# Attention and LN pipeline: retimed row-work turns, key-sum denominators and deviation jobs, with the early FFN weight fetches issued from the ACT queue

A Trainium2 kernel in raw Bass, reviewed for correctness before it was run.

## The reference

~~~python
import numpy as np
import jax
import jax.numpy as jnp
def _softmax(x, axis=-1):
    return jax.nn.softmax(x, axis=axis)
def _gelu(x):
    return jax.nn.gelu(x, approximate=True)
def _silu(x):
    return jax.nn.silu(x)
def _sigmoid(x):
    return jax.nn.sigmoid(x)
def _layernorm(x, axis=-1, eps=1e-05):
    m = jnp.mean(x, axis=axis, keepdims=True)
    v = jnp.var(x, axis=axis, keepdims=True)
    return (x - m) / jnp.sqrt(v + eps)
def _scatter_add(tgt, idx, src, axis=0):
    return tgt.at[idx].add(src)
def _segment_sum(src, seg, n):
    return jax.ops.segment_sum(src, seg, n)
kernel_name = 'mk_sandwich_d1_jaxref_r4_4a7449'
def setup_inputs(seed: int=0):
    np.random.seed(seed)
    _w = jnp.asarray
    def _L0_attn_setup():
        import jax, jax.numpy as jnp
        import numpy as np
        import math
        HIDDEN = 512
        NUM_HEADS = 16
        HEAD_SIZE = HIDDEN // NUM_HEADS
        BATCH = 2
        SEQ = 512
        key = jax.random.key(seed)
        k_x, k_wq, k_bq, k_wo, k_bo = jax.random.split(key, 5)
        scale_in = 1.0 / math.sqrt(HIDDEN)
        return {'x': jax.random.normal(k_x, (BATCH, SEQ, HIDDEN), dtype=jnp.float32), 'Wqkv': jax.random.normal(k_wq, (HIDDEN, 3 * HIDDEN), dtype=jnp.float32) * scale_in, 'bqkv': jax.random.normal(k_bq, (3 * HIDDEN,), dtype=jnp.float32) * 0.01, 'Wo': jax.random.normal(k_wo, (HIDDEN, HIDDEN), dtype=jnp.float32) * scale_in, 'bo': jax.random.normal(k_bo, (HIDDEN,), dtype=jnp.float32) * 0.01}
    _L0_attn_in = _L0_attn_setup()
    def _L0_ffn_setup():
        import jax, jax.numpy as jnp
        import numpy as np
        ZERO_POINT = 128.0
        def _dequant(wq, scale):
            return (wq.astype(jnp.float32) - ZERO_POINT) * scale[:, None]
        key = jax.random.key(seed)
        ks = jax.random.split(key, 7)
        H, I = (512, 2048)
        B, S = (2, 512)
        hidden_state = jax.random.normal(ks[0], (B, S, H), dtype=jnp.float32)
        gate_w = jax.random.randint(ks[1], (I, H), 0, 64, dtype=jnp.int32)
        up_w = jax.random.randint(ks[2], (I, H), 0, 64, dtype=jnp.int32)
        down_w = jax.random.randint(ks[3], (H, I), 0, 64, dtype=jnp.int32)
        gate_scale = jax.random.uniform(ks[4], (I,), dtype=jnp.float32) * 0.02
        up_scale = jax.random.uniform(ks[5], (I,), dtype=jnp.float32) * 0.02
        down_scale = jax.random.uniform(ks[6], (H,), dtype=jnp.float32) * 0.02
        return {'hidden_state': hidden_state, 'gate_w': gate_w, 'gate_scale': gate_scale, 'up_w': up_w, 'up_scale': up_scale, 'down_w': down_w, 'down_scale': down_scale}
    _L0_ffn_in = _L0_ffn_setup()
    _d = {'L0_attn_x': _L0_attn_in['x'], 'L0_attn_Wqkv': _L0_attn_in['Wqkv'], 'L0_attn_bqkv': _L0_attn_in['bqkv'], 'L0_attn_Wo': _L0_attn_in['Wo'], 'L0_attn_bo': _L0_attn_in['bo'], 'L0_ffn_gate_w': _L0_ffn_in['gate_w'], 'L0_ffn_gate_scale': _L0_ffn_in['gate_scale'], 'L0_ffn_up_w': _L0_ffn_in['up_w'], 'L0_ffn_up_scale': _L0_ffn_in['up_scale'], 'L0_ffn_down_w': _L0_ffn_in['down_w'], 'L0_ffn_down_scale': _L0_ffn_in['down_scale']}
    _x0 = _d['L0_attn_x']
    _d['L0_attn_x'] = jax.random.normal(jax.random.fold_in(jax.random.key(seed), 1), (4, 1024, 512), dtype=_x0.dtype)
    del _x0
    return _d
def reference(L0_attn_x, L0_attn_Wqkv, L0_attn_bqkv, L0_attn_Wo, L0_attn_bo, L0_ffn_gate_w, L0_ffn_gate_scale, L0_ffn_up_w, L0_ffn_up_scale, L0_ffn_down_w, L0_ffn_down_scale):
    def _L0_attn_ref(x, Wqkv, bqkv, Wo, bo):
        import jax, jax.numpy as jnp
        import numpy as np
        import math
        HIDDEN = 512
        NUM_HEADS = 16
        HEAD_SIZE = HIDDEN // NUM_HEADS
        BATCH = 2
        SEQ = 512
        b, s, _ = x.shape
        kqv = x @ Wqkv + bqkv
        kqv = kqv.reshape(b, s, 3, NUM_HEADS, HEAD_SIZE)
        q = kqv[:, :, 0]
        k = kqv[:, :, 1]
        v = kqv[:, :, 2]
        scores = jnp.einsum('bsnh,btnh->bnst', k, q) / math.sqrt(HEAD_SIZE)
        ones = jnp.ones_like(scores)
        scores = jnp.triu(scores) + -10000.0 * jnp.tril(ones, k=-1)
        attn = jax.nn.softmax(scores, axis=2)
        out = jnp.einsum('bnkq,bknh->bqnh', attn, v)
        out = out.reshape(b, s, NUM_HEADS * HEAD_SIZE)
        return out @ Wo + bo
    def _L0_ffn_ref(hidden_state, gate_w, gate_scale, up_w, up_scale, down_w, down_scale):
        import jax, jax.numpy as jnp
        import numpy as np
        ZERO_POINT = 128.0
        def _dequant(wq, scale):
            return (wq.astype(jnp.float32) - ZERO_POINT) * scale[:, None]
        Wg = _dequant(gate_w, gate_scale)
        Wu = _dequant(up_w, up_scale)
        Wd = _dequant(down_w, down_scale)
        g = jnp.einsum('bsh,ih->bsi', hidden_state, Wg)
        u = jnp.einsum('bsh,ih->bsi', hidden_state, Wu)
        h = jax.nn.silu(g) * u
        return jnp.einsum('bsi,hi->bsh', h, Wd)
    x = L0_attn_x
    x = x + _layernorm(_L0_attn_ref(_layernorm(x, axis=-1), L0_attn_Wqkv, L0_attn_bqkv, L0_attn_Wo, L0_attn_bo), axis=-1)
    x = x + _layernorm(_L0_ffn_ref(_layernorm(x, axis=-1), L0_ffn_gate_w, L0_ffn_gate_scale, L0_ffn_up_w, L0_ffn_up_scale, L0_ffn_down_w, L0_ffn_down_scale), axis=-1)
    return x
_drawn_inputs = setup_inputs
def setup_inputs(seed=0):
    import zlib
    import numpy as np
    out = dict(_drawn_inputs(seed))
    spreads = {}
    factors = {}
    for name, (base, spread) in spreads.items():
        noise = np.random.default_rng([zlib.crc32(name.encode()), seed]).standard_normal(out[name].shape)
        drawn = base * np.exp(spread * noise) if base else spread * noise
        out[name] = jnp.asarray(drawn.astype(out[name].dtype))
    for name, factor in factors.items():
        out[name] = (out[name] * factor).astype(out[name].dtype)
    return out
~~~

## The kernel before

This version passed the check below.

Parts that the change does not touch are left out, as marked.

~~~python
from contextlib import ExitStack
import concourse.bass as bass
from concourse import mybir
from concourse.alu_op_type import AluOpType as ALU
F32 = mybir.dt.float32
F32R = mybir.dt.float32r
F16 = mybir.dt.float16
BF16 = mybir.dt.bfloat16
I32 = mybir.dt.int32
ACT = mybir.ActivationFunctionType
AX = mybir.AxisListType
B, S, D = 4, 1024, 512
NH, HD = 16, 32
I = 2048
EPS = 1e-5
NG = 4 * B
NT = B * S // 128
XS = 1024.0
T = 4096.0
MROW = 32768.0
HBOUND = (128.0 * D) ** 2
HMAX = 60000.0
TERMS = ((0, 0), (1, 0), (0, 1))
STEPS = [(j, kb) for j in range(2) for kb in range(4 * j + 3)]
NS = len(STEPS)
# ... lines 26 to 32 left out
FFN = [(4, c) for c in range(8)] + [(2 * m + half, c) for half in range(2) for m in range(2) for c in range(4)]
RAW = [1 if i < 8 else (i + 2) % 4 for i in range(len(FFN))]
RAW_NO = [RAW[:i + 1].count(RAW[i]) for i in range(len(FFN))]
RAW_BEFORE = [max([k for k in range(i) if RAW[k] == RAW[i]], default=None) for i in range(len(FFN))]
BY = ["act"] * 10 + ["pool"] * 10 + ["dve"] * 4
SUMS = NG - 2
def first_den(n, j):
    return 4 * j if n < SUMS else 0
def staged(kinds, items):
    n = len(kinds)
    return [[(kinds[s], items[i - s]) for s in reversed(range(n)) if 0 <= i - s < len(items)]
            for i in range(len(items) + n - 1)]
LOTS = [[(2, 0, 384, 0)], [(1, 0, 256, 0), (0, 0, 128, 256)], [(3, 0, 512, 0)], [(6, 512, 384, 0)],
        [(5, 512, 256, 0), (4, 512, 128, 256)], [(4, 0, 512, 0)], [(5, 0, 512, 0)], [(6, 0, 512, 0)],
        [(7, 0, 512, 0)], [(7, 512, 512, 0)]]
EARLY = 2
def pooled(n, s):
    return n % 4 == 2 and (s < 4 or s == NS - 1)
def diagonal(qb, k0, w):
    return k0 + w == (qb + 1) * 128
LN1 = ("ln1_stats", "ln1_norm", "ln1_turn")
LN2 = ("wo_stats", "wo_z", "residual", "norm2", "turn2")
DEV_FOR = {"ln1_norm": "ln1_stats", "wo_z": "wo_stats", "norm2": "residual"}
def with_dev(job):
    return [("dev", DEV_FOR[job[0]], job[1]), job] if job[0] in DEV_FOR else [job]
def projections(n):
    b, g = divmod(n, 4)
    out = {}
    if n + 2 < NG:
        for i, s in enumerate(((0, 2, 3, 7) if b else (1, 3, 7, 9), (0, 1, 2, 3), (1, 3, 7, 9), (1, 2, 3, 8))[g]):
            out[s] = ("qk", n + 2, i % 2, i // 2)
    if n == 0:
        for i, s in enumerate((0, 2, 5, 8)):
            out[s] = ("vproj", 4 + i)
    if b + 1 < B:
        first = 8 * b + 8 + (0, 0, 2, 7)[g]
        for i, s in enumerate(((), (7, 9), (0, 2, 4, 6, 8), (0,))[g]):
            out[s] = ("vproj", first + i)
    if g == 3:
        for i, s in enumerate((5, 7, 9)):
            out[s] = ("woproj", 8 * b + i)
    elif b > 0 and g < 2:
        for i, s in enumerate(((1, 5, 8, 9), (5,))[g]):
            out[s] = ("woproj", 8 * b - 8 + (3, 7)[g] + i)
    return out
def adding(step):
    return step < NS * SUMS and 5 <= step % NS <= 7
def row_work():
    room = {}
    for n in range(NG):
        for s, (j, kb) in enumerate(STEPS):
            room[NS * n + s] = 18 - (24 if s in (0, 3) else 10 if s == NS - EARLY else 0)
        for s, job in projections(n).items():
            room[NS * n + s] += 19 if job[0] == "qk" else 12
    cost = {"ln1_stats": 9, "ln1_turn": 7, "wo_stats": 9, "residual": 17, "turn2": 7}
    chains = []
    for n in range(NG):
        b, g = divmod(n, 4)
        chains += [(NS * n + s + 1, LN2, job[1]) for s, job in projections(n).items() if job[0] == "woproj"]
        if g == 1 and b + 1 < B:
            chains += [(NS * n + (0, 1, 2, 3, 4, 5, 6, 7)[k], LN1, 8 * b + 8 + k) for k in range(8)]
    at = {}
    untaken = 0
    def free(kind, step):
        return kind in ("ln1_turn", "turn2") and pooled(*divmod(step, NS))
    chains.sort(key=lambda c: (c[1] is LN2, c[0]))
    left = [[first, list(kinds), t] for first, kinds, t in chains]
    for step in range(NS * NG + 24):
        for chain in left:
            ready, kinds, t = chain
            if ready > step or not kinds:
                continue
            kind = kinds[0]
            if kind == "residual" and ("wo_stats", t - 2) in at and at.get(("turn2", t - 2), step) >= step:
                continue
            if kind == "residual" and adding(step):
                continue
            if kind == "ln1_stats" and t >= 10 and at.get(("ln1_norm", t - 2), step) + 2 > step:
                continue
            if kind in ("ln1_norm", "norm2") and untaken == 2 or kind in cost and not free(kind, step) and (
                    room.get(step, 99) < cost[kind]):
                continue
            untaken += {"ln1_norm": 1, "norm2": 1, "ln1_turn": -1, "turn2": -1}.get(kind, 0)
            if kind in cost and step in room and not free(kind, step):
                room[step] -= cost[kind]
            at[kind, t] = step
            chain[0] = step + 1
            kinds.pop(0)
    return at
def products_of(step, n, s):
    if step is None:
        return []
    summed = step[0] < SUMS and step[1] == 1 and step[2] < 4
    out = [] if summed else [("den",) + step]
    out.append(("num",) + step)
    if summed and step[2] > 0:
        out += [("sum",) + step + (h,) for h in (0, 2) if h == 0 or s != 7]
    return out + [("den", n, 1, 0)] * (s == NS - 1 and n < SUMS)
LAST = (124, 125, 126, 127)
def order_of_jobs():
    plan = []
    add = plan.append
    first = [[each for job in lot for each in with_dev(job)] for lot in staged(LN1, list(range(8)))]
    plan += [("load_xs", 0), ("load_xs", 1), ("load_w", 0), ("load_xs", 2), ("load_xs", 3), ("load_bias",)]
    plan += [("load_w", 1), ("load_w", 2), ("load_rows",), ("load_w", 3), ("ones_rows", 1)]
    for t in range(0, 4, 2):
        plan += [("ln1_stats", t), ("ln1_stats", t + 1), ("devs", t)]
    plan += [("ln1_norm", 0), ("ln1_norm", 1), ("ln1_stats", 4), ("ln1_stats", 5), ("devs", 4)]
    plan += [("ln1_turn", 0), ("ln1_norm", 2), ("ln1_turn", 1), ("ln1_norm", 3)]
    plan += [("ln1_stats", 6), ("ln1_stats", 7), ("devs", 6), ("square", 0)]
    plan += [("ln1_turn", 2), ("ln1_norm", 4), ("norms", 0), ("ln1_turn", 3), ("ln1_norm", 5), ("norm_max", 0), ("bias_max",)]
    plan += [("ln1_turn", 4), ("ln1_norm", 6), ("square", 1), ("ln1_turn", 5), ("ln1_norm", 7), ("norms", 1)]
    plan += [("ln1_turn", 6), ("norm_max", 1), ("ln1_turn", 7), ("inverses", 0), ("qk_scale", 0), ("split", 0)]
    plan += [("inverses", 1), ("qk_scale", 1), ("split", 1), ("square", 2), ("qk", 0, 0, 0), ("qk", 0, 1, 0)]
    plan += [("norms", 2), ("norm_max", 2), ("mjob", 0, 0), ("qk", 0, 0, 1), ("square", 3), ("mjob", 0, 1)]
    plan += [("qk", 0, 1, 1), ("inverses", 2), ("split", 2), ("mjob", 0, 2), ("ones_rows", 0), ("packs", 0)]
    fill = [("qk", 1, i % 2, i // 2) for i in range(4)] + [("vproj", t) for t in range(4)]
    for i in range(3, len(LOTS)):
        add(fill.pop(0))
        if i == 4:
            plan += [("norms", 3), ("norm_max", 3), ("load_scales",)]
        if i == 6:
            plan += [("inverses", 3), ("vo_scale",)]
        add(("mjob", 0, i))
    plan += [("mjoin", 0), ("mturn", 0)] + fill
    plan += [("packs", 1), ("load_x", 8), ("load_x", 9)] + [("mjob", 1, i) for i in range(EARLY)]
    rows = {}
    for job, step in row_work().items():
        rows.setdefault(step, []).append(job)
    pend = None
    for n in range(NG):
        b, g = divmod(n, 4)
        if n == NG - 4:
            plan += [("ffn_fetch", 0)]
        if g == 3:
            plan += [("load_xr", 8 * b), ("load_xr", 8 * b + 1)]
        if n == NG - 1:
            add(("load_x2", 0))
        ends = projections(n)
        for s, (j, kb) in enumerate(STEPS):
            here = rows.get(NS * n + s, [])
            add(("step", n, s))
            plan += [("dev", DEV_FOR[job[0]], job[1]) for job in here if job[0] in DEV_FOR]
            lot, of = (s + EARLY, n + 1) if s < NS - EARLY else (s + EARLY - NS, n + 2)
            if of < NG:
                add(("mjob", of, lot))
            plan += [job for job in here if job[0] in ("ln1_turn", "turn2")]
            if (s == 1 and n > 0) or s == 4:
                add(("halve", n if s == 4 else n - 1, 0 if s == 4 else 1))
            products = products_of(pend, n, s)
            if n < NG - 2:
                plan += products
            plan += [("score", n, j, kb, h) for h in range(4)]
            if n < NG - 2 and pend is not None and last(*pend[1:]):
                plan += [("invert",) + pend[:2], ("normalise",) + pend[:2]]
            if s == 7 and n < NG - 2:
                add(("sum",) + pend + (2,))
            if s == NS - EARLY and n + 1 < NG:
                plan += [("mjoin", n + 1), ("mturn", n + 1)]
            if n >= NG - 2:
                plan += products
                if last(*pend[1:]):
                    plan += [("invert",) + pend[:2], ("normalise",) + pend[:2]]
            plan += [job for job in here if job[0] not in ("ln1_turn", "turn2")]
            if n == 0 and s in (3, 4, 5, 6):
                add(("split_o", s - 3))
            if n == 0 and s in (7, 9):
                add(("ffn_scales", s // 8))
            if s in ends:
                add(ends[s])
            if n == NG - 3 and s == 4:
                plan += [("ffn_fetch", 8), ("ffn_fetch", 9)]
            if n == NG - 3 and s == NS - 2:
                plan += [("ffn_fetch", 10)]
            plan += [each for i in range(24) if ffn_step(i) == NS * n + s
                     for each in [("ffn_load", i)] + [("ffn_fetch", k) for k in range(24) if RAW_BEFORE[k] == i]]
            pend = (n, j, kb)
        if n + 2 < NG:
            add(("packs", n + 2))
    plan += [("den",) + pend, ("num",) + pend, ("invert",) + pend[:2], ("normalise",) + pend[:2], ("halve",) + pend[:2]]
    tail = [with_dev(job) for s in range(12) for job in rows.get(NS * NG + s, [])]
    started = max(job[1] for job in plan if job[0] == "woproj") + 1
    left = list(range(started, NT))
    for i in range(2 * len(left) + len(LN2) - 1):
        tail.append([each for k, t in enumerate(left) if 0 <= i - 2 * k <= len(LN2)
                     for each in with_dev(((("woproj",) + LN2)[i - 2 * k], t))])
    plan += [("load_x2", 1), ("load_x1", 0), ("load_x1", 1), ("load_ds",)]
    later = []
    for n in range(128):
        if 3 <= n < 3 + len(tail):
            plan += tail[n - 3]
        add(("gate_up", n))
        if 2 <= n < LAST[0] + 2:
            add(("down", n - 2))
            if (n - 2) % 16 == 15:
                for s in range(4):
                    add(("scale_out", (n - 2) // 16, s))
                    later.append(("finish", (n - 2) // 16, s))
        if later and n % 2:
            add(later.pop(0))
    assert not later
    plan += [("last_down", s, jobs) for s, jobs in ((0, LAST[:3]), (1, LAST[:3]), (0, LAST[3:]), (1, LAST[3:]), (2, LAST),
                                                    (3, LAST))]
    plan += [("scale_out", 7, s) for s in range(4)]
    plan += [("finish", 7, s) for s in range(4)]
    return plan
def ffn_step(i):
    return NS * (NG - 4) + 3 + 2 * i if i < 8 else NS * (NG - 2) - 2 + i - 8
PLAN = order_of_jobs()
def ordinals():
    seen, out = {}, {}
    for job in PLAN:
        seen[job[0]] = seen.get(job[0], 0) + 1
        out[job] = seen[job[0]]
    return out, seen
NO, TOTAL = ordinals()
STAT, DEV, SHIFT = {}, {}, {}
for job in PLAN:
    if job[0] in ("ln1_stats", "wo_stats", "residual"):
        STAT[job] = len(STAT) + 1
    elif job[0] == "dev":
        DEV[job[1:]] = len(DEV) + 1
        SHIFT[job[1:]] = len(SHIFT) + 1
    elif job[0] == "devs":
        for t in (job[1], job[1] + 1):
            DEV["ln1_stats", t] = len(DEV) + 1
            SHIFT["ln1_stats", t] = len(SHIFT) + 1
    elif job[0] == "scale_out" and job[1] == 7 or job[0] == "finish" and job[1] < 7:
        STAT["finish", job[1], job[2]] = len(STAT) + 1
        DEV["finish", job[1], job[2]] = len(DEV) + 1
        if job[1] == 7:
            SHIFT["finish", job[1], job[2]] = len(SHIFT) + 1
STAT_JOB = {no: job for job, no in STAT.items()}
NORMED = {}
for job in PLAN:
    if job[0] in ("ln1_norm", "norm2"):
        NORMED[("ln1_turn" if job[0] == "ln1_norm" else "turn2", job[1])] = len(NORMED) + 1
USE = {no: job for job, no in NORMED.items()}
ON_POOL, now = {}, None
for job in PLAN:
    if job[0] == "step":
        now = job
    elif job[0] in ("ln1_turn", "turn2"):
        ON_POOL[job] = now is not None and pooled(*now[1:])
BANK, FORMER, held = {}, {}, {}
RING, FREE, attention, feed = [0, 1, 2, 3, 4, 5], [5, 6, 7], False, False
def take(use, bank):
    BANK[use] = bank
    FORMER[use] = held.get(bank)
    held[bank] = use
for job in PLAN:
# ... lines 284 to 305 left out
    elif kind == "den":
        if job[3] == first_den(job[1], job[2]):
            FREE = [5]
# ... lines 309 to 324 left out
SMALL = {}
# ... lines 326 to 330 left out
WORK = {"ln1_stats": 9, "wo_stats": 9, "residual": 17, "ln1_turn": 7, "turn2": 7, "vproj": 8, "woproj": 8,
# ... lines 332 to 341 left out
LOT_NO = {job[1:]: NO[job] for job in PLAN if job[0] == "mjob"}
SUMMED = [i for i, (j, kb) in enumerate(STEPS) if j == 1 and kb < 4]
# ... lines 344 to 349 left out
STEP = {(n, j, kb): NS * n + i + 1 for n in range(NG) for i, (j, kb) in enumerate(STEPS)}
DIAG = {step: i + 1 for i, step in enumerate(step for step in STEP if step[2] >= 4 * step[1])}
# ... lines 352 to 362 left out
def build(nc, x, wqkv, bcols, bqkv, wo, bo, wg, wu, gs, us, wd, ds, out):
    ctx = ExitStack()
    with ctx:
# ... lines 366 to 378 left out
        ctx.enter_context(nc.sbuf_tensor("fence", [128, (end - base) // 4 - 32], F32))
        A = Map(base)
        a0 = A.at
        W = [A(f"w{p}", [128, 4, 1536], F16) for p in "hl"]
# ... lines 383 to 386 left out
        V = [V0, A("v1", [128, 8, 512], F32)]
# ... lines 388 to 394 left out
        WO = [A(f"wo{p}", [128, 4, 512], F16) for p in "hl"]
# ... lines 396 to 428 left out
        GU = Bm("gu", [128, 4, 2, I], F16)
# ... lines 430 to 432 left out
        WD = Map(a1 - 16384)("wd", [128, 16, 512], F16)
# ... lines 434 to 449 left out
        ps = ctx.enter_context(nc.psum_tensor("ps", [128, 8, 512], F32))
        NUM, DEN = ps[:, 6, :], ps[:, 7, :]
        x1d = nc.dram_tensor("x1d", (B * S, D), F32, kind="Internal").ap()
        x2d = nc.dram_tensor("x2d", (B * S, 1024), F16, kind="Internal").ap()
        xf = x.rearrange("b s d -> (b s) d")
        of = out.rearrange("b s d -> (b s) d")
        def sem(name):
            return ctx.enter_context(nc.semaphore(name))
# ... lines 458 to 496 left out
        def converted(e, jobs):
            for name in ("act", "pool", "dve"):
                if name in BY[:jobs]:
                    e.wait_ge(s_cv[name], BY[:jobs].count(name))
        def lower_half(no):
            return s_lo[(no - 1) % 2], (no - 9) // 2 + 1
        def lower_half_of_rows(e, engine, job):
            no = NORMED[job]
            k = (no - 1) % 2
            e.wait_ge(s_xh if job[0] == "ln1_turn" else s_x2h, NO[job])
            engine.tensor_tensor(xh[:, k, 1, :], xn[:, k, :], xh[:, k, 0, :], ALU.subtract).then_inc(s_lo[k], 1)
        def halves_sent(e, no):
# ... lines 509 to 526 left out
        SCALED = SMALL[("vo_scale",)]
        def raw_of_ffn(i):
            which, c = FFN[i]
            k = RAW[i]
# ... lines 531 to 536 left out
        def attention_over(e):
            e.wait_ge(s_sc, TOTAL["score"])
            e.wait_ge(s_ex, TOTAL["score"])
            e.wait_ge(s_dg, 2 * len(DIAG))
            e.wait_ge(s_num, TOTAL["num"])
        block = ctx.enter_context(nc.Block())
        @block.sync
        def _(sp):
            e = Engine(sp)
            wv = wqkv.rearrange("(c p) n -> p c n", p=128)
            def load_xr(t):
                e.wait_ge(s_wl, 16)
                if t >= 2:
                    e.wait_ge(d_o1[t % 2], 16 * (t // 2))
                    e.wait_ge(s_xn, NORMED["turn2", t - 2])
                sp.dma_start(xr[:, t % 2, :], xf[t * 128:(t + 1) * 128, :]).then_inc(d_xr[t % 2], 16)
            for job in PLAN:
# ... lines 554 to 558 left out
                elif kind == "load_x" or kind == "ln1_norm" and 8 <= a[0] < NT - 2:
                    t = a[0] if kind == "load_x" else a[0] + 2
                    if t >= 10:
                        e.wait_ge(s_xn, NORMED["ln1_turn", t - 2])
                    sp.dma_start(xin[:, t % 2, :], xf[t * 128:(t + 1) * 128, :]).then_inc(d_x[t % 2], 16)
                elif kind == "load_w":
                    m = a[0]
                    src = wv[:, :, m * 512:(m + 1) * 512] if m < 3 else wo.rearrange("(c p) n -> p c n", p=128)
                    sp.dma_start(rawof(m), src).then_inc(d_w[m], 16)
                elif kind == "load_bias":
                    sp.dma_start(braw[:], bqkv.partition_broadcast(128)).then_inc(d_bias, 16)
# ... lines 570 to 579 left out
                elif kind == "packs":
                    n = a[0]
                    i = n % 2
                    if n >= 2:
                        e.wait_ge(s_sc, NO["score", n - 2, 1, 6, 3])
                    for m, r, p in ((0, 0, 0), (0, 1, 0), (1, 0, 0), (1, 2, 0), (0, 2, 1), (1, 1, 1)):
                        e.wait_ge((s_qh, s_ql)[p], NO["qk", n, m, 1])
# ... lines 587 to 618 left out
                elif kind == "ffn_fetch":
                    i = a[0]
                    if i == 0:
                        e.wait_ge(s_xn, NORMED["ln1_turn", NT - 1])
                    if RAW[i] == 0:
                        e.wait_ge(d_p[0], packed(NG - 2))
                        e.wait_ge(s_mr, reduced(NG - 2, len(LOTS) - 1, 3))
                    if RAW[i] >= 2:
                        e.wait_ge(s_qk, TOTAL["qk"])
                        e.wait_ge(s_v, TOTAL["vproj"])
                    if RAW_BEFORE[i] is not None:
                        k = RAW_BEFORE[i]
                        e.wait_ge(s_cv[BY[k]], BY[:k + 1].count(BY[k]))
                    ra, src, _ = raw_of_ffn(i)
                    sp.dma_start(ra, src).then_inc(d_raw[RAW[i]], 16)
                elif kind == "load_x2" or kind == "gate_up" and a[0] % 16 == 15 and a[0] // 16 + 2 < 8:
                    Tt = a[0] if kind == "load_x2" else a[0] // 16 + 2
# ... lines 636 to 673 left out
        def _(pe):
# ... lines 675 to 685 left out
            for job in PLAN:
# ... lines 687 to 765 left out
                elif kind in ("den", "num"):
# ... lines 767 to 769 left out
                    if kind == "den":
# ... lines 771 to 773 left out
                        if kb < 4 * j and n < SUMS:
                            e.wait_ge(s_sum, NO["sum", n, 1, 3, 2])
                    elif kb == 0 and (n, j) != (0, 0):
                        e.wait_ge(s_at, 2 * n + j)
# ... lines 778 to 781 left out
                    for kb_, at, q0 in blocks(j, kb):
                        if kind == "num":
                            e.wait_ge(s_vw, NO["vproj", b * 8 + kb_])
                        for h in range(4):
                            e.wait_ge(s_ex, NO["score", n, j, kb, h])
                            rows = slice(32 * h, 32 * h + 32)
                            heads = ones[:] if kind == "den" else V[b % 2][:, kb_, g * 128 + 32 * h:g * 128 + 32 * h + 32]
                            mm = pe.matmul((DEN if kind == "den" else NUM)[rows, q0:512], heads,
                                           Pt[:, ks, h, at:at + 512 - q0],
                                           start=kb_ == (first_den(n, j) if kind == "den" else 0),
                                           stop=kb_ == 4 * j + 3)
                    mm.then_inc(s_den if kind == "den" else s_num, 1)
                elif kind == "gate_up":
                    n = a[0]
# ... lines 796 to 835 left out
        def _(act):
            e = Engine(act)
            def normalised(dst, src, job):
                m = (STAT[job] - 1) % 8
                e.wait_ge(s_nb, SHIFT[job])
# ... lines 841 to 847 left out
            for job in PLAN:
                kind, a = job[0], job[1:]
                if kind == "square":
                    m = a[0]
                    e.wait_ge(d_w[m], 16)
                    act.activation(sq[:, :, m * 512:(m + 1) * 512], rawof(m), ACT.Square).then_inc(s_sq, 1)
                elif kind == "split_o":
                    c = a[0]
                    e.wait_ge(s_pn, pn(3, 2))
                    act.activation(WO[0][:, c, :], woraw[:, c, :], ACT.Copy, scale=N_(15, 16)).then_inc(s_wh, 1)
                elif kind == "split":
                    m = a[0]
                    e.wait_ge(s_pn, pn(m, 2))
                    for c in range(4):
                        act.activation(halves(m)[0][:, c, :], rawof(m)[:, c, :], ACT.Copy, scale=N_(12 + m, 13 + m)
                                       ).then_inc(s_wh, 1)
                elif kind in ("ln1_norm", "norm2"):
                    t = a[0]
                    no = NORMED["ln1_turn" if kind == "ln1_norm" else "turn2", t]
                    if 2 < no <= 10:
                        e.wait_ge(s_tr, NO[USE[no - 2]])
                    elif no > 10:
                        e.wait_ge(*lower_half(no - 2))
                    src, of_stats = (rows1(t), "ln1_stats") if kind == "ln1_norm" else (xr[:, t % 2, :], "residual")
                    normalised(xn[:, (no - 1) % 2, :], src, (of_stats, t)).then_inc(s_xn, 1)
                elif kind == "wo_z":
                    t = a[0]
                    normalised(yt[:, t % 2, :], yt[:, t % 2, :], ("wo_stats", t)).then_inc(s_z, 1)
                elif kind == "ln1_turn":
                    t = a[0]
                    if t < 8:
                        e.wait_ge(s_tr, NO[job])
                        act.activation(xT[:, t, 0, :, :], ps[:, BANK[job], :].rearrange("p (c n) -> p c n", c=4),
                                       ACT.Copy).then_inc(s_xh, 1)
                    else:
                        upper_half(NORMED[job]).then_inc(s_xh, 1)
                elif kind == "halve":
                    n, j = a
                    e.wait_ge(s_small, SCALED)
                    e.wait_ge(s_at, NO[job])
                    act.activation(rec[:], rec[:], ACT.Identity, bias=bvcol[:, n % 4:n % 4 + 1]).then_inc(s_ab, 1)
                elif kind == "turn2":
                    upper_half(NORMED[job]).then_inc(s_x2h, 1)
                elif kind == "qk":
# ... lines 892 to 894 left out
                    bk = ps[:, BANK[job], :]
                    e.wait_ge(s_small, SMALL["qk_scale", m])
                    if n >= 2:
                        e.wait_ge(d_p[n % 2], packed(n - 2))
                        e.wait_ge(s_mx, reduced(n - 2, len(LOTS) - 1, 3))
                    e.wait_ge(s_qk, NO[job])
                    act.activation(stage[:, m, 0, j * 512:(j + 1) * 512], bk, ACT.Identity, scale=N_(32 + m, 33 + m),
                                   bias=abcol[:, 4 * m + g:4 * m + g + 1]).then_inc(s_qh, 1)
                    if NO[job] > 2:
                        e.wait_ge(s_ql, NO[job] - 2)
                    act.activation(tq[:, (NO[job] - 1) % 2, :], bk, ACT.Identity, scale=N_(32 + m, 33 + m),
                                   bias=abcol[:, 4 * m + g:4 * m + g + 1]).then_inc(s_tq, 1)
                elif kind == "vproj":
                    t = a[0]
                    b = t // 8
                    e.wait_ge(s_small, SCALED)
                    if b == 1:
                        e.wait_ge(s_us, 2)
                    if b >= 2:
                        e.wait_ge(s_num, STEP[4 * (b - 2) + 3, 1, 6])
                    e.wait_ge(s_v, NO[job])
                    act.activation(V[b % 2][:, t % 8, :], ps[:, BANK[job], :], ACT.Copy, scale=c_v).then_inc(s_vw, 1)
                elif kind == "score":
                    n, j, kb, h = a
                    step = STEP[a[:3]]
                    off = begin(j, kb)
                    e.wait_ge(s_small, SCALED)
                    if BEFORE[step] is not None:
                        before = divmod(BEFORE[step] - 1, NS)
                        e.wait_ge(s_num, BEFORE[step])
                        if before[0] >= SUMS:
                            pass
                        elif before[1] == SUMMED[0]:
                            e.wait_ge(s_den, NO["den", before[0], 1, 0])
                        elif before[1] in SUMMED:
                            e.wait_ge(s_sum, NO[("sum", before[0]) + STEPS[before[1]] + (h // 2 * 2,)])
                    e.wait_ge(s_sc, NO[job])
                    act.activation(Pt[:, PBUF[step], h, off:512], ps[:, BANK[job], off:512], ACT.Exp, scale=esc
                                   ).then_inc(s_ex, 1)
                elif kind == "ffn_load" and BY[a[0]] == "act":
                    i = a[0]
                    if FFN[i][0] == 4:
                        e.wait_ge(s_num, STEP[11, 1, 6])
                    else:
                        e.wait_ge(s_qk, TOTAL["qk"])
                        e.wait_ge(s_v, TOTAL["vproj"])
                    e.wait_ge(d_raw[RAW[i]], 16 * RAW_NO[i])
                    ra, _, dst = raw_of_ffn(i)
                    act.activation(dst, ra, ACT.Copy, bias=-128.0).then_inc(s_cv["act"], 1)
                elif kind == "gate_up":
                    n = a[0]
                    i = n % 16
                    e.wait_ge(s_us, 7)
                    if n == 0:
                        attention_over(e)
                    elif n >= 2:
                        e.wait_ge(s_hf, n - 1)
                    e.wait_ge(s_g, n + 1)
                    act.activation(sg[:, n % 2, :], ps[:, BANK["gate", n], :], ACT.Silu, scale=gsc[:, i:i + 1]
                                   ).then_inc(s_sg, 1)
                    if n >= 4:
                        e.wait_ge(s_dwn, down_value(n - 4))
                    e.wait_ge(s_hf, n + 1)
                    act.activation(hh[:, n % 4, :], hf[:, n % 2, :], ACT.Copy).then_inc(s_hh, 1)
                elif kind == "finish" and a[0] == 7:
                    s = a[1]
                    e.wait_ge(s_y, 4 * 7 + s + 1)
                    normalised(yy[:, s, :], yy[:, s, :], job).then_inc(s_z2, 1)
        @block.vector
        def _(dve):
            e = Engine(dve)
            def stats(src, job):
                no = STAT[job]
                if no > 3:
                    e.wait_ge(s_mv, no - 3)
                dve.bn_stats(st[:, (no - 1) % 3, :], src).then_inc(s_st, 1)
                e.wait_ge(s_st, no)
                if no > 8:
                    e.wait_ge(*used(no - 8))
                dve.bn_aggr(mv[:, (no - 1) % 8, :], st[:, (no - 1) % 3, :]).then_inc(s_mv, 1)
            def normalised(dst, src, job):
                m = (STAT[job] - 1) % 8
                e.wait_ge(s_rs, DEV[job])
                return dve.tensor_scalar(dst, src, mv[:, m, 0:1], rs[:, m, 1:2], ALU.subtract, ALU.mult)
            for job in PLAN:
                kind, a = job[0], job[1:]
                if kind == "ln1_stats":
# ... lines 982 to 986 left out
                    stats(rows1(t), job)
                elif kind == "ln1_turn" and a[0] < 8:
                    t = a[0]
                    e.wait_ge(s_xh, NO[job])
                    dve.tensor_tensor(xT[:, t, 1, :, :], ps[:, BANK[job], :].rearrange("p (c n) -> p c n", c=4),
                                      xT[:, t, 0, :, :], ALU.subtract).then_inc(s_xl, 1)
                elif kind in ("ln1_turn", "turn2") and not ON_POOL[job]:
                    lower_half_of_rows(e, dve, job)
                elif kind == "bias_max":
# ... lines 996 to 1074 left out
                elif kind == "mjoin":
                    n = a[0]
                    of_all = mcol[:, n % 2, 0:32].rearrange("p (h q) -> p h q", h=4)[:, :, 4:8]
                    e.wait_ge(s_mr, reduced(n, len(LOTS) - 1, 3))
                    dve.tensor_tensor(of_all, of_all, mcol[:, n % 2, 32:48].rearrange("p (h q) -> p h q", h=4), ALU.max
                                      ).then_inc(s_mj, 1)
# ... lines 1081 to 1090 left out
                elif kind == "invert":
                    n, j = a
                    e.wait_ge(s_den, NO["den", n, j, 4 * j + 2])
                    if NO[job] > 1:
                        e.wait_ge(s_al, NO[job] - 1)
# ... lines 1096 to 1106 left out
                elif kind == "woproj":
# ... lines 1108 to 1110 left out
                    if t >= 2:
                        e.wait_ge(s_x1, NO["residual", t - 2])
                    e.wait_ge(s_wo, NO[job])
                    dve.scalar_tensor_tensor(out=yt[:, t % 2, :], in0=ps[:, BANK[job], :], scalar=c_o, in1=bo_b[:],
                                             op0=ALU.mult, op1=ALU.add).then_inc(s_yt, 1)
                elif kind == "wo_stats":
                    t = a[0]
                    e.wait_ge(s_yt, NO["woproj", t])
                    stats(yt[:, t % 2, :], job)
                elif kind == "residual":
# ... lines 1121 to 1123 left out
                    e.wait_ge(s_z, NO["wo_z", t])
                    dve.tensor_tensor(xr[:, k, :], yt[:, k, :], xr[:, k, :], ALU.add).then_inc(s_x1, 1)
                    e.wait_ge(s_x1, NO[job])
                    stats(xr[:, k, :], job)
                elif kind == "ffn_load" and BY[a[0]] == "dve":
                    i = a[0]
                    e.wait_ge(s_qk, TOTAL["qk"])
                    e.wait_ge(s_v, TOTAL["vproj"])
                    e.wait_ge(d_raw[RAW[i]], 16 * RAW_NO[i])
                    ra, _, dst = raw_of_ffn(i)
                    dve.tensor_scalar(dst, ra, -128.0, 1.0, ALU.add, ALU.mult).then_inc(s_cv["dve"], 1)
                elif kind == "gate_up":
                    n = a[0]
# ... lines 1137 to 1161 left out
                elif kind == "finish":
# ... lines 1163 to 1168 left out
                    e.wait_ge(s_z2, NO[job])
                    dve.tensor_tensor(yy[:, s, :], yy[:, s, :], x1in[:, Tt % 2, s, :], ALU.add).then_inc(s_fo, 1)
        @block.gpsimd
        def _(pool):
# ... lines 1173 to 1194 left out
            def deviation(job, scale):
                no = DEV[job]
                m = (STAT[job] - 1) % 8
                e.wait_ge(s_mv, STAT[job])
                pool.tensor_scalar(rs[:, m, 0:1], mv[:, m, 1:2], EPS, scale ** -2, ALU.add, ALU.mult).then_inc(s_var, 1)
                e.wait_ge(s_const, 10)
                e.wait_ge(s_var, no)
                pool.tensor_tensor(rs[:, m, 1:2], rs[:, m, 0:1], half[:, 0:1], ALU.pow).then_inc(s_rs, 1)
            for job in PLAN:
# ... lines 1204 to 1240 left out
                elif kind == "norm_max":
# ... lines 1242 to 1253 left out
                    e.wait_ge(s_pn, pn(m, 3))
                    pool.tensor_tensor(N_(16 + m, 17 + m), N_(22 + m, 23 + m), N_(4 + m, 5 + m), ALU.add).then_inc(s_pn, 1)
                    e.wait_ge(s_pn, pn(m, 4))
                    pool.tensor_scalar(N_(25 + m, 26 + m), N_(16 + m, 17 + m), sc_, lo_, ALU.mult, ALU.max
# ... lines 1258 to 1274 left out
                elif kind == "sum":
                    n, j, kb, h = a
                    e.wait_ge(s_num, STEP[n, 1, 0])
                    e.wait_ge(s_ex, NO["score", n, j, kb, h + 1])
                    if kb > 1:
                        e.wait_ge(s_sum, NO["sum", n, j, kb - 1, h])
                    pool.tensor_tensor(Pt[:, 2, h:h + 2, :], Pt[:, 2, h:h + 2, :], Pt[:, PBUF[STEP[a[:3]]], h:h + 2, :],
                                       ALU.add).then_inc(s_sum, 1)
                elif kind == "halve":
                    n, j = a
# ... lines 1285 to 1291 left out
                elif kind == "ffn_load" and BY[a[0]] == "pool":
                    i = a[0]
                    e.wait_ge(s_qk, TOTAL["qk"])
                    e.wait_ge(s_v, TOTAL["vproj"])
                    e.wait_ge(d_raw[RAW[i]], 16 * RAW_NO[i])
                    ra, _, dst = raw_of_ffn(i)
                    pool.tensor_scalar(dst, ra, -128.0, 1.0, ALU.add, ALU.mult).then_inc(s_cv["pool"], 1)
                elif kind in ("ln1_turn", "turn2") and ON_POOL[job]:
                    lower_half_of_rows(e, pool, job)
def kernel(L0_attn_x, L0_attn_Wqkv, L0_attn_bqkv, L0_attn_Wo, L0_attn_bo, L0_ffn_gate_w, L0_ffn_gate_scale,
# ... lines 1302 to 1321 left out
    args = {k: nc.dram_tensor("in_" + k, a.shape, mybir.dt.from_np(a.dtype), kind="ExternalInput").ap()
            for k, a in arrays.items()}
    out = nc.dram_tensor("out_x", (B, S, D), F32, kind="ExternalOutput").ap()
# ... lines 1325 to 1328 left out
~~~

## The change

The change smooths the load on Pool, DVE and SP in the attention phase. Row turns are taken strictly in the order of their norms and, in the groups with `step // NS % 4 == 1`, kept out of the steps where Pool adds up the probabilities. The last pair of sums now stands wholly behind that step's scores, and the summed denominator matmul moves to the start of the next group. Some deviation jobs also go behind the scores, and seven FFN fetches leave SP for the ACT queue, where their conversions run.

~~~diff
--- before.py
+++ after.py
@@ -91,9 +91,9 @@
         chains += [(NS * n + s + 1, LN2, job[1]) for s, job in projections(n).items() if job[0] == "woproj"]
         if g == 1 and b + 1 < B:
             chains += [(NS * n + (0, 1, 2, 3, 4, 5, 6, 7)[k], LN1, 8 * b + 8 + k) for k in range(8)]
     at = {}
-    untaken = 0
+    untaken = []
     def free(kind, step):
         return kind in ("ln1_turn", "turn2") and pooled(*divmod(step, NS))
     chains.sort(key=lambda c: (c[1] is LN2, c[0]))
     left = [[first, list(kinds), t] for first, kinds, t in chains]
@@ -104,16 +104,21 @@
                 continue
             kind = kinds[0]
             if kind == "residual" and ("wo_stats", t - 2) in at and at.get(("turn2", t - 2), step) >= step:
                 continue
-            if kind == "residual" and adding(step):
+            if adding(step) and (kind == "residual" or step // NS % 4 == 1 and kind in ("ln1_turn", "turn2")):
                 continue
             if kind == "ln1_stats" and t >= 10 and at.get(("ln1_norm", t - 2), step) + 2 > step:
                 continue
-            if kind in ("ln1_norm", "norm2") and untaken == 2 or kind in cost and not free(kind, step) and (
-                    room.get(step, 99) < cost[kind]):
+            if kind in ("ln1_norm", "norm2") and len(untaken) == 2 or (
+                    kind in ("ln1_turn", "turn2") and untaken[0] != t):
                 continue
-            untaken += {"ln1_norm": 1, "norm2": 1, "ln1_turn": -1, "turn2": -1}.get(kind, 0)
+            if kind in cost and not free(kind, step) and room.get(step, 99) < cost[kind]:
+                continue
+            if kind in ("ln1_norm", "norm2"):
+                untaken.append(t)
+            if kind in ("ln1_turn", "turn2"):
+                untaken.pop(0)
             if kind in cost and step in room and not free(kind, step):
                 room[step] -= cost[kind]
             at[kind, t] = step
             chain[0] = step + 1
@@ -124,11 +129,11 @@
         return []
     summed = step[0] < SUMS and step[1] == 1 and step[2] < 4
     out = [] if summed else [("den",) + step]
     out.append(("num",) + step)
-    if summed and step[2] > 0:
-        out += [("sum",) + step + (h,) for h in (0, 2) if h == 0 or s != 7]
-    return out + [("den", n, 1, 0)] * (s == NS - 1 and n < SUMS)
+    if summed and step[2] in (1, 2):
+        out += [("sum",) + step + (h,) for h in (0, 2)]
+    return [("den",) + step[:2] + (0,)] * (s == 0 and step[0] < SUMS) + out
 LAST = (124, 125, 126, 127)
 def order_of_jobs():
     plan = []
     add = plan.append
@@ -171,9 +176,12 @@
         ends = projections(n)
         for s, (j, kb) in enumerate(STEPS):
             here = rows.get(NS * n + s, [])
             add(("step", n, s))
-            plan += [("dev", DEV_FOR[job[0]], job[1]) for job in here if job[0] in DEV_FOR]
+            plan += [("act_fetch", i) for i in range(1, 8) if ffn_step(i - 1) + 1 == NS * n + s]
+            devs = [("dev", DEV_FOR[job[0]], job[1]) for job in here if job[0] in DEV_FOR]
+            soon = 1 if s < 3 else len(devs)
+            plan += devs[:soon]
             lot, of = (s + EARLY, n + 1) if s < NS - EARLY else (s + EARLY - NS, n + 2)
             if of < NG:
                 add(("mjob", of, lot))
             plan += [job for job in here if job[0] in ("ln1_turn", "turn2")]
@@ -181,13 +189,13 @@
                 add(("halve", n if s == 4 else n - 1, 0 if s == 4 else 1))
             products = products_of(pend, n, s)
             if n < NG - 2:
                 plan += products
-            plan += [("score", n, j, kb, h) for h in range(4)]
+            plan += [("score", n, j, kb, h) for h in range(4)] + devs[soon:]
             if n < NG - 2 and pend is not None and last(*pend[1:]):
                 plan += [("invert",) + pend[:2], ("normalise",) + pend[:2]]
             if s == 7 and n < NG - 2:
-                add(("sum",) + pend + (2,))
+                plan += [("sum",) + pend + (h,) for h in (0, 2)]
             if s == NS - EARLY and n + 1 < NG:
                 plan += [("mjoin", n + 1), ("mturn", n + 1)]
             if n >= NG - 2:
                 plan += products
@@ -204,9 +212,9 @@
                 plan += [("ffn_fetch", 8), ("ffn_fetch", 9)]
             if n == NG - 3 and s == NS - 2:
                 plan += [("ffn_fetch", 10)]
             plan += [each for i in range(24) if ffn_step(i) == NS * n + s
-                     for each in [("ffn_load", i)] + [("ffn_fetch", k) for k in range(24) if RAW_BEFORE[k] == i]]
+                     for each in [("ffn_load", i)] + [("ffn_fetch", k) for k in range(8, 24) if RAW_BEFORE[k] == i]]
             pend = (n, j, kb)
         if n + 2 < NG:
             add(("packs", n + 2))
     plan += [("den",) + pend, ("num",) + pend, ("invert",) + pend[:2], ("normalise",) + pend[:2], ("halve",) + pend[:2]]
@@ -930,8 +938,13 @@
                             e.wait_ge(s_sum, NO[("sum", before[0]) + STEPS[before[1]] + (h // 2 * 2,)])
                     e.wait_ge(s_sc, NO[job])
                     act.activation(Pt[:, PBUF[step], h, off:512], ps[:, BANK[job], off:512], ACT.Exp, scale=esc
                                    ).then_inc(s_ex, 1)
+                elif kind == "act_fetch":
+                    i = a[0]
+                    e.wait_ge(s_cv["act"], i)
+                    ra, src, _ = raw_of_ffn(i)
+                    act.dma_start(ra, src).then_inc(d_raw[RAW[i]], 16)
                 elif kind == "ffn_load" and BY[a[0]] == "act":
                     i = a[0]
                     if FFN[i][0] == 4:
                         e.wait_ge(s_num, STEP[11, 1, 6])
~~~

## The check

The check is the build for the chip, then a run in the instruction-level simulator with its race detector on. The run must end, and the outputs must be finite and agree with the reference within bounds. The ways it can end:

A. it passes
B. a data race: two accesses to the same memory (SBUF, PSUM or DRAM) that nothing orders, a PSUM bank conflict among them
C. a semaphore race: a wait that different increments can meet, or an increment or clear that is not ordered with a wait and can change what the wait sees
D. deadlock or hang: instructions wait on each other for ever, whether the build finds the cycle, the simulator stops, or the run times out
E. NaN or inf turns up in an output or on the way
F. wrong values: finite, but they differ from the reference by more than the check allows
G. a read of memory that was never written or still holds another tile's data, or an access out of bounds
H. the build refuses the kernel: no space, an operand or instruction that the hardware rules do not allow, or a check of the builder such as low-precision accumulation
I. the chip stops the program with an error

## The review, before the run

Every engine walks `PLAN` in order, so a moved job is safe from deadlock if each wait still points at work placed earlier. Where it does not, the producer's engine must still be able to reach the producer.

**Row scheduler against fixed consumers (main deadlock risk).** Turns are now refused at s = 5..7 when `step // NS % 4 == 1`, and `untaken[0] != t` forces FIFO order. `qk` and `vproj` keep fixed steps, so a late turn would hang PE and ACT.
- n=1: turns 8..15 land at steps 12, 13, 18, 19, 19, 20, 23, 23. The deadlines are 17, 19, 20, 21, 24, 26, 27, 27.
- n=5, which also carries LN2 chains: turn2 5 is held from 55 to 58, with `untaken` at [5, 18]. Turns 16..23 land at 53, 54, 59, 60, 60, 63, 63, 66. The deadlines are 57, 59, 60, 61, 64, 66, 67, 67. Tile 23 has one step to spare.
- n=9 repeats n=5 shifted by 40, with the same room values.
- n=13 has no LN1. turn2 22 moves to 138 and turn2 23 stays at 141.

A turn opens its step and the projection closes it, so equality would also be fine.

**yt reuse.** DVE `woproj` waits `s_x1, NO["residual", t - 2]`. Residuals 0..5 fall at 38, 41, 44, 48, 49, 52. Woproj 2..7 sit at 39, 41, 45, 48, 49, 55. At equal steps the residual precedes `ends[s]`. The tail chains end at step 164, inside the twelve steps collected.

**xn and xh slots.** Norm `no` waits `lower_half(no - 2)`. FIFO with at most two untaken means that turn is already planned, since turns precede norms within a step. Increments of `s_lo[k]` from DVE and Pool stay chained through that wait.

**Statistics slots.** Around n=5 the longest stat-to-norm gap is ln1 19, at 55 and 59. Only seven more stats are issued by step 64, so the eight slots do not wrap onto an unfinished norm. `DEV` and `SHIFT` are numbered from `PLAN`, and a delayed dev still precedes its norm.

**Sums.** The order stays (1,h), (2,h), (3,h), so `NO["sum", ...]` is unchanged. Exp of (1,5) waits for the (1,3) sums when its buffer last held them, and those sums precede it. The `s_sum` chain orders successive Pool additions into `Pt[:, 2]`.

**Denominator.** The order was (1,4), (1,5), (1,0), (1,6) and still is, so `s_den` numbers, the start at kb 4 and the stop at kb 7 are unchanged. `first_den` is 4 here, so the moved job does not alter `FREE`. Group 13's job is emitted at n=14, s=0, behind the scores but before its (1,6) part.

**Pt[2] reuse: least trusted place.** The exp that next uses this buffer waits for `("den", n, 1, 0)`. If the omitted `PBUF` table gave buffer 2 to step 9, that exp would wait for a job one step ahead. An `mjob` needing a score bank could then block PE before it got there. A next use at step 0 or step 3 is safe. At n=14, s=0, `mjob` (15, 2) and four scores precede the job on PE. The fixed `Pt[:, 2]` accumulator suggests alternation of the other buffers, which makes step 3 the likely next user.

**ACT fetches.** `act_fetch` i sits at steps 124..136, after `ffn_load` i-1 and before `ffn_load` i. It waits `s_cv["act"] >= i`, exactly the number of completed conversions. Only one transfer on `d_raw[1]` is in flight at a time, and each load waits `16 * (i + 1)`. SP's fetch 11 waits `s_cv["act"] >= 8`, so the increments of the two queues are ordered. No fetch is lost or doubled: `range(8, 24)` drops exactly 1..7. The Trainium skill's "DMA: Bandwidth & Descriptors" page allows plain DMAs from ACT, and an ordinary DMA beside a transpose needs no extra guard.

**Numerics and shapes.** Operands, accumulation order and dtypes are untouched.

Chances: A 80, B 4, C 3, D 8, E 1, F 1, G 1, H 1, I 1.

Forecast: A.

## The result

The version passed the check.

## An earlier try

An earlier version of this change deadlocked:

~~~text
DeadlockException: Deadlock detected!
simulate(): machine quiescent with 55 timeline(s) still parked — deadlock:
  core 0 I-12034: parked on SemWait { wait: SyncWait { sync_type: semaphore, id: 176, ant_name: Some("s_sc"), wait_mode: sem_ge_imm, wait_value: Some(198), wait_reg: None }, receive_overhead_ns: 8 }
  core 0 I-12036: parked on DeviceAcquire { device: Engine { engine: Activation, component: WAIT_STAGE }, role: OTHER, parts: DeviceParts { mask: 65535, mode: 0 } }
  core 0 I-12038: parked on DeviceAcquire { device: Engine { engine: Activation, component: WAIT_STAGE }, role: OTHER, parts: DeviceParts { mask: 65535, mode: 0 } }
  core 0 I-12040: parked on DeviceAcquire { device: Engine { engine: Activation, component: WAIT_STAGE }, role: OTHER, parts: DeviceParts { mask: 65535, mode: 0 } }
  core 0 I-15277: parked on SemWait { wait: SyncWait { sync_type: semaphore, id: 193, ant_name: Some("s_x1"), wait_mode: sem_ge_imm, wait_value: Some(4), wait_reg: None }, receive_overhead_ns: 11 }
  core 0 I-18740: parked on SemWait { wait: SyncWait { sync_type: semaphore, id: 177, ant_name: Some("s_ex"), wait_mode: sem_ge_imm, wait_value: Some(198), wait_reg: None }, receive_overhead_ns: 35 }
[cut]
~~~

From that version to this one:

~~~diff
--- before.py
+++ after.py
@@ -84,41 +84,46 @@
             room[NS * n + s] = 18 - (24 if s in (0, 3) else 10 if s == NS - EARLY else 0)
         for s, job in projections(n).items():
             room[NS * n + s] += 19 if job[0] == "qk" else 12
     cost = {"ln1_stats": 9, "ln1_turn": 7, "wo_stats": 9, "residual": 17, "turn2": 7}
     chains = []
     for n in range(NG):
         b, g = divmod(n, 4)
         chains += [(NS * n + s + 1, LN2, job[1]) for s, job in projections(n).items() if job[0] == "woproj"]
         if g == 1 and b + 1 < B:
-            chains += [(NS * n + (-1, 0, 1, 2, 3, 4, 5, 6)[k], LN1, 8 * b + 8 + k) for k in range(8)]
+            chains += [(NS * n + (0, 1, 2, 3, 4, 5, 6, 7)[k], LN1, 8 * b + 8 + k) for k in range(8)]
     at = {}
-    untaken = 0
+    untaken = []
     def free(kind, step):
         return kind in ("ln1_turn", "turn2") and pooled(*divmod(step, NS))
     chains.sort(key=lambda c: (c[1] is LN2, c[0]))
     left = [[first, list(kinds), t] for first, kinds, t in chains]
     for step in range(NS * NG + 24):
         for chain in left:
             ready, kinds, t = chain
             if ready > step or not kinds:
                 continue
             kind = kinds[0]
             if kind == "residual" and ("wo_stats", t - 2) in at and at.get(("turn2", t - 2), step) >= step:
                 continue
-            if kind in ("residual", "ln1_turn", "turn2") and adding(step):
+            if adding(step) and (kind == "residual" or step // NS % 4 == 1 and kind in ("ln1_turn", "turn2")):
                 continue
             if kind == "ln1_stats" and t >= 10 and at.get(("ln1_norm", t - 2), step) + 2 > step:
                 continue
-            if kind in ("ln1_norm", "norm2") and untaken == 2 or kind in cost and not free(kind, step) and (
-                    room.get(step, 99) < cost[kind]):
+            if kind in ("ln1_norm", "norm2") and len(untaken) == 2 or (
+                    kind in ("ln1_turn", "turn2") and untaken[0] != t):
                 continue
-            untaken += {"ln1_norm": 1, "norm2": 1, "ln1_turn": -1, "turn2": -1}.get(kind, 0)
+            if kind in cost and not free(kind, step) and room.get(step, 99) < cost[kind]:
+                continue
+            if kind in ("ln1_norm", "norm2"):
+                untaken.append(t)
+            if kind in ("ln1_turn", "turn2"):
+                untaken.pop(0)
             if kind in cost and step in room and not free(kind, step):
                 room[step] -= cost[kind]
             at[kind, t] = step
             chain[0] = step + 1
             kinds.pop(0)
     return at
 def products_of(step, n, s):
     if step is None:
         return []
~~~

## Which parts matter

Each of these was run through the same check:

- the change without its part at lines 208 to 934 (from `for each in [("ffn_load", i)] + [("ffn_fetch", k) for k in range(24) i`) of the kernel before: passed the check

## Why

**The woproj/residual order on DVE decides it, and the earlier try shows it.** DVE `woproj` t runs `e.wait_ge(s_x1, NO["residual", t - 2])` before writing `yt[:, t % 2, :]`. Both jobs are in DVE's own in-order stream, so residual t-2 must stand before woproj t in `PLAN`. `projections(4)` fixes woproj 5 at step 48, but `row_work()` places residual 3 by room.

Replaying the scheduler by hand, residuals 0, 1 and 2 land at 38, 41 and 44, so residual 3 is number 4. norm2 2 lands at 45.

- **Earlier try.** Turns were refused in adding steps of every group, so turn2 2 could not go at 46 or 47. At step 48 the room is 18 - 10 + 12 = 20. Chain 2 comes first and turn2 2 takes 7, leaving 13, but residual 3 costs 17. It goes to step 49, where stats 16 takes 9 of 30 and leaves 21.
- **The wait that results.** In code order the waiter, woproj 5 (step 48), comes first. The holder, residual 3 (step 49), comes after it on the same engine. DVE waits for `s_x1` to reach 4 from its own later instruction.

The trace shows a park on `s_x1` with wait value 4. It also shows a wait for `s_sc` to reach 198 = 4·49 + 2, the second score of step 49, which is where a stop of DVE at step 48 would soon be felt.

**What the passing version does.** The refusal is narrowed by `step // NS % 4 == 1`, so group 4 is exempt. turn2 2 takes 7 of 18 at step 46. At step 48 residual 3 takes 17 of 20. Residual 3 and woproj 5 now share a step, and the plan emits `here` before `add(ends[s])`, so residual comes first. Residual 1 with woproj 3 (41) and residual 4 with woproj 6 (49) are ties of the same kind. Emitting `ends[s]` before the row work would put each of these three waits ahead of its producer, and DVE would hang at the first (not run).

The return of LN1 to offsets 0..7 does not affect this pair, since nothing of group 5 is placed before step 49. The FIFO rule protects norm `no`, which for `no` above 10 waits on `lower_half(no - 2)`. By count it changes step 58, where ln1_turn 18 would otherwise take 7 of the 8 units ahead of turn2 5. Neither edit was run alone.

**The rest of the change was the same in the deadlocked version.** The sums keep their order (1,h), (2,h), (3,h). The moved `den` keeps its place between (1,5) and (1,6), so the `NO` values of these jobs, accumulation start and stop are unchanged.

**ACT fetches.** `act_fetch` i falls at step 122 + 2i, after `ffn_load` i-1 at 121 + 2i and before `ffn_load` i at 123 + 2i. Its wait `s_cv["act"]` ≥ i equals the count SP used. With the lines from `range(8, 24)` to the ACT handler reverted, SP does those fetches and the check also passes, so this part is not needed for correctness. Keeping the handler but restoring `range(24)` would fetch each of 1..7 twice and push `d_raw[1]` past its counts (not run).

**Not settled.** The trace does not name the engine of the `s_x1` wait, and other engines may wait on that semaphore in left-out lines. Why PE stopped after 197 scores is also in left-out lines. The three scheduler edits were only run together.

## On a chip

The pass says nothing about whether the retiming is faster: the Trainium skill's "DMA: Bandwidth & Descriptors" page says ACT and SP transfers share the same 16 engines, so the move adds no transfer bandwidth; it takes the issue of seven fetches and their waits on `s_cv` off SP. The order the fix relies on is each engine's program order plus semaphores, by the code; no chip run is shown.

## The review in hindsight

The forecast was right. The step that decided it was the yt-reuse paragraph: it set residuals 38, 41, 44, 48, 49, 52 against woproj 39, 41, 45, 48, 49, 55 and added "At equal steps the residual precedes `ends[s]`". That is the relation the earlier try broke, with residual 3 at 49 against woproj 5 at 48.

Two limits remain. The review named `Pt[2]` reuse as the place deserving least trust and put the `qk`/`vproj` deadlines first, while three of six residual pairs had no slack at all. It also counted this relation only for tiles 0 to 7 and did not spell out the later batches. The room sum at step 48, 20 against 7 and 17, was computable from the printed code and would have shown how close the schedule stands to a hang.

## What to carry to other kernels

When a schedule is generated by a greedy placer with a room budget, refusing a cheap job in some steps can push it onto a later step and evict an expensive one. Compare the new position of every freely placed job with the fixed jobs that wait on it, above all where both run on the same in-order engine. Treat equal steps as zero slack and find the line that emits one before the other.
